# A change to a kernel

A Trainium2 kernel in raw Bass. Each change is traced through the code before it is run; then its result is given, and at the end why.

## The inputs

The reference program's inputs, by name, type and shape:

~~~text
x: float32 [8, 128, 256]
ctx_2048: float32 [8, 128, 256]
mask_BxS2_bk0: bool [8, 128]
L0_attn_Wq: float32 [256, 256]
L0_attn_bq: float32 [256]
L0_attn_Wk: float32 [256, 64]
L0_attn_bk: float32 [64]
L0_attn_Wv: float32 [256, 64]
L0_attn_bv: float32 [64]
L0_attn_Wo: float32 [64, 256]
L0_attn_bo: float32 [256]
L0_ffn_w_gate_up: float32 [1408, 256]
L0_ffn_w_down: float32 [256, 704]
~~~

## The kernel

This version passes the check below. Parts that the changes do not touch are left out, as marked.

~~~python
from contextlib import ExitStack
import numpy as np
import concourse.bass as bass
from concourse import mybir
F32 = mybir.dt.float32
F32R = mybir.dt.float32r
BF16 = mybir.dt.bfloat16
I16 = mybir.dt.int16
U8 = mybir.dt.uint8
ALU = mybir.AluOpType
ACT = mybir.ActivationFunctionType
AX = mybir.AxisListType
N_Q, N_KV = 16, 4
LN_EPS = 1e-5
QMAX = 127.0
Q_EPS = 1e-8
MASKED = -1e30
ATTENTION = (0, 1, 2, 3, 4)
FFN = (0, 1, 2, 3, 4, 5)
def rope_table(tokens, d):
    inv_freq = (1.0 / np.float32(10000.0) ** (np.arange(d // 2, dtype=np.float32) * np.float32(2.0) / np.float32(d)))
    emb = np.arange(tokens, dtype=np.float32)[:, None] * inv_freq.astype(np.float32)[None, :]
    cos, sin = np.cos(emb), np.sin(emb)
    return np.concatenate([cos, cos, -sin, sin], axis=1).astype(np.float32)
def decoder_layer(nc, x, ctx_in, mask, Wq, bq, Wk, bk, Wv, bv, Wo, bo, w_gu, w_down, rope, out):
    B, T, D = x.shape
    P = 128
    G = N_Q // N_KV
    H = N_KV
    DH = D // N_Q
    CKV = H * DH
    DC = D // P
    FF = w_down.shape[1]
    WT = 2 * FF // P
    FH = FF // 2
    FC = -(-FF // P)
    FL = FF - (FC - 1) * P
    QKV = 3 * CKV
    W1_FIRST = 4
    SELF_SCALE = 1.0 / float(np.sqrt(np.float32(DH)))
    CROSS_SCALE = 1.0 / float(np.sqrt(np.float32(D)))
    assert T == P and B % 2 == 0 and 2 * FF % P == 0 and FH <= 512 and WT == B + 3
    with ExitStack() as stack:
        def sb(name, shape, dt=F32):
            return stack.enter_context(nc.sbuf_tensor(name, shape, dt))
        ident = sb("ident", [P, P])
        ident_b = sb("ident_b", [P, P], BF16)
        causal = sb("causal", [P, H, T], BF16)
        ones = sb("ones", [P, P])
        ones_b = sb("ones_b", [3, P], BF16)
        exp_first = sb("exp_first", [1, 1])
        big_row = sb("big_row", [1, P], BF16)
        pow_exp = sb("pow_exp", [P, B])
        rope_sb = sb("rope_sb", [P, 4 * (DH // 2)])
        wq_raw = sb("wq_raw", [P, DC, D])
        wk_raw = sb("wk_raw", [P, DC, CKV])
        wqkv = sb("wqkv", [P, DC, QKV])
# ... lines 58 to 83 left out
        ln1_mv = sb("ln1_mv", [P, B, 2])
        ln1_var = sb("ln1_var", [P, B])
        ln1_negmean = sb("ln1_negmean", [P, B])
        ln1_affine = sb("ln1_affine", [P, B, 2])
        ln1_now = [sb(f"ln1_now{i}", [P, 2]) for i in range(2)]
        xn1 = [sb(f"xn1_{i}", [P, D]) for i in range(2)]
        xn1_T = sb("xn1_T", [P, DC, T])
        rot_cos = sb("rot_cos", [P, 2 * CKV])
        rot_sin = sb("rot_sin", [P, 2 * CKV])
        qk_rot = sb("qk_rot", [P, 2 * CKV])
        v_ones = [sb(f"v_ones{i}", [P, H, DH + 1]) for i in range(2)]
        head_block = sb("head_block", [CKV, H, T])
        qk_T = [sb(f"qk_T{i}", [CKV, 2, T]) for i in range(2)]
        k_block = [sb(f"k_block{i}", [CKV, H, T]) for i in range(2)]
        s_negmax = sb("s_negmax", [P, H])
        s_shifted = sb("s_shifted", [P, H, T])
        p_self = [sb(f"p_self{i}", [P, H, T]) for i in range(2)]
        p_self_T = sb("p_self_T", [P, H, T])
        y_rsum = sb("y_rsum", [P, H])
        y_aug = sb("y_aug", [P, CKV + 1])
        y_T = sb("y_T", [CKV + 1, T])
        x1_sum = sb("x1_sum", [P, 1])
        x1_negmean = [sb(f"x1_negmean{i}", [P, 1]) for i in range(2)]
# ... lines 107 to 139 left out
        h_amax = sb("h_amax", [P, 1])
        h_max_scaled = sb("h_max_scaled", [P, 1])
        h_scale = [sb(f"h_scale{i}", [P, 1]) for i in range(2)]
        h_scale_d = [sb(f"h_scale_d{i}", [P, 1]) for i in range(2)]
        h_inv = sb("h_inv", [P, 1])
        h_factor = [sb(f"h_factor{i}", [P, 1]) for i in range(2)]
        h_int = sb("h_int", [P, FF], I16)
        h_T = sb("h_T", [P, FC, T], BF16)
        ffn = [sb(f"ffn{i}", [P, D]) for i in range(2)]
        bank = [stack.enter_context(nc.psum_tensor(f"bank{i}", [P, 512], F32)) for i in range(8)]
        ps_lnw = bank[0]
        ps_qkv = bank[1]
        ps_c = bank[2]
        ps_s = bank[3]
        ps_p = bank[4]
        ps_y = bank[5]
        ps_xc = bank[6]
        ps_r = bank[7]
        YT0, YO0 = P, 2 * P
        ps_w2 = [bank[1], bank[3]]
        ps_w2_row = bank[4]
        ps_x = bank[0]
        ps_gate = [bank[1], bank[3]]
        ps_up = [bank[4], bank[5]]
        ps_h = bank[6]
        ps_d = bank[2]
        names = """waits_passed ident_zero ident_ready ident_b_ready causal_zero causal_ready const_ready pow_exp_ready
            wqkv_q wqkv_ready bias_q b_parts_ready excluded_ready any_valid_ready valid_psum valid_ready
            ln1_stats_done ln1_mv_done ln1_var_ready ln1_rstd_done ln1_ready exp_loaded b_step ln1_now_ready zeros_ready
            xn1_ready xn1_transposed xn1_T_ready qkv_done rot_cos_done rot_sin_done qk_ready v_ready
            qk_transposed qk_T_ready k_block_ready head_rows head_block_ready
            scores_done negmax_done shifted_ready p_ready p_transposed p_T_ready y_done y_rsum_done y_ready
            y_transposed y_T_ready attn_done x1_ready
            x1_negmean_done x1_sumsq_done ln2_var_done ln2_rstd_ready c_scale_ready xc_ready xc_transposed xc_T_ready
            cross_scores_done cross_negmax_done cross_bias_ready cross_p_ready cross_p_transposed cross_p_T_ready
            readout_done cross_rsum_done cross_factor_done x2_ready
            w1_amax_done w1_scale_done w1_inv_ready w1_int_ready w1_q_ready w1_transposed w1_hi_ready w1_lo_ready
            w2_amax_done w2_scale_done w2_inv_ready w2_int_ready w2_diag_ready w2_transposed w2_evacuated w2_T_ready
            w2_row_done w2_row_ready
            ln3_stats_done ln3_mv_done ln3_var_ready ln3_rstd_ready xn3_ready x_amax_done x_scale_done x_scale_h_ready x_inv_ready
            x_int_ready x_transposed x_T_ready gate_done up_done gate_ready up_ready hid_ready
# ... lines 181 to 183 left out
        s = {n: stack.enter_context(nc.semaphore(n)) for n in names}
        x_in_loaded = [stack.enter_context(nc.semaphore(f"x_in_loaded{i}")) for i in range(2)]
        ctx_loaded = [stack.enter_context(nc.semaphore(f"ctx_loaded{i}")) for i in range(2)]
        out_stored = [stack.enter_context(nc.semaphore(f"out_stored{i}")) for i in range(2)]
        def done(eng, name, j):
            eng.wait_ge(s[name], j + 1)
        def free(eng, name, j, back=1):
            if type(j) is int and j < back:
                return
            eng.wait_ge(s[name], j + 1 - back)
        def passed(eng):
            eng.sem_inc(s["waits_passed"], 1)
        def at(half, u, back):
            q = (u - back) // 2
            return 2 * half + (u - back), (u - back) % 2, half + q
        block = stack.enter_context(nc.Block())
        @block.sync
        def _(sp):
            def load_x(j, par):
                sp.dma_start(x_in[par][:, :], x[j]).then_inc(x_in_loaded[par], 16)
            def load_ctx(j, par):
                sp.dma_start(ctx_sb[par][:, :], ctx_in[j]).then_inc(ctx_loaded[par], 16)
            load_x(0, 0)
            sp.dma_start(b_raw[:, 0:D], bq.unsqueeze(0).to_broadcast([3, D])).then_inc(s["bias_loaded"], 16)
            sp.dma_start(b_raw[:, D:D + CKV], bk.unsqueeze(0).to_broadcast([3, CKV])).then_inc(s["bias_loaded"], 16)
            sp.dma_start(b_raw[:, D + CKV:D + 2 * CKV], bv.unsqueeze(0).to_broadcast([3, CKV])).then_inc(s["bias_loaded"], 16)
            sp.dma_start(wq_raw[:, :, :], Wq.rearrange("(c p) n -> p c n", p=P)).then_inc(s["wqkv_loaded"], 16)
            sp.dma_start(wk_raw[:, :, :], Wk.rearrange("(c p) n -> p c n", p=P)).then_inc(s["wqkv_loaded"], 16)
# ... lines 212 to 216 left out
            sp.dma_start(resid[:, :, :], x.rearrange("b t d -> t b d")).then_inc(s["resid_loaded"], 16)
            sp.dma_start(mask_row[:, :], mask.rearrange("b t -> (b t)").unsqueeze(0)).then_inc(s["mask_loaded"], 16)
            sp.dma_start(wo_aug[0:CKV, :], Wo).then_inc(s["wo_loaded"], 16)
            sp.dma_start(wo_aug[CKV:CKV + 1, :], bo.unsqueeze(0)).then_inc(s["wo_loaded"], 16)
            sp.dma_start(w1_raw[:, W1_FIRST:WT, :], w1_tiles[:, W1_FIRST:WT, :]).then_inc(s["w1_loaded"], 16)
            load_ctx(0, 0)
# ... lines 223 to 247 left out
        def _(pe):
            def transpose_xn1(half, u):
                k, par, n = at(half, u, 0)
                free(pe, "w1_lo_ready", 2 * k if type(k) is int and k < 3 else k + 3)
                done(pe, "xn1_ready", k)
                for c in range(DC):
                    last = nc.tensor.transpose(ps_lnw[:, c * T:(c + 1) * T], xn1[par][:, c * P:(c + 1) * P], ident[:, :])
                last.then_inc(s["xn1_transposed"], 1)
# ... lines 256 to 266 left out
                for c in range(DC):
                    last = nc.tensor.matmul(ps_qkv[:, 0:QKV], xn1_T[:, c, :], wqkv[:, c, :],
                                            start=False, stop=c == DC - 1)
                last.then_inc(s["qkv_done"], 1)
            def transpose_qk(half, u):
                k, _, _ = at(half, u, 0)
                done(pe, "qk_ready", k)
                passed(pe)
                for i in range(2):
                    last = nc.tensor.transpose(ps_qkv[0:CKV, D + i * T:D + (i + 1) * T],
                                               qk_rot[:, i * CKV:(i + 1) * CKV], ident[:, :])
                last.then_inc(s["qk_transposed"], 1)
            def self_scores(half, u):
                j, par, _ = at(half, u, 0)
                nc.tensor.matmul(ps_s[:, :], ident_b[:, :], causal[:, :, :], start=True, stop=False)
                done(pe, "k_block_ready", j)
                nc.tensor.matmul(ps_s[:, :], qk_T[par][:, 0, :], k_block[par][:, :, :],
                                 start=False, stop=True).then_inc(s["scores_done"], 1)
            def transpose_p(half, u):
                j, par, _ = at(half, u, 1)
                done(pe, "p_ready", j)
                for h in range(H):
                    last = nc.tensor.transpose(ps_p[:, h * T:(h + 1) * T], p_self[par][:, h, :], ident[:, :])
                last.then_inc(s["p_transposed"], 1)
            def weigh_values(half, u):
                j, par, _ = at(half, u, 1)
                done(pe, "p_T_ready", j)
                free(pe, "x1_ready", j)
                for h in range(H):
                    last = nc.tensor.matmul(ps_y[:, h * (DH + 1):(h + 1) * (DH + 1)], p_self_T[:, h, :],
                                            v_ones[par][:, h, :], start=True, stop=True)
                last.then_inc(s["y_done"], 1)
            def transpose_y(half, u):
                j, _, _ = at(half, u, 2)
                done(pe, "y_ready", j)
                nc.tensor.transpose(ps_y[0:CKV + 1, YT0:YT0 + T], y_aug[:, :], ident[:, :]).then_inc(s["y_transposed"], 1)
            def project_out(half, u):
                j, _, _ = at(half, u, 2)
                done(pe, "y_T_ready", j)
                nc.tensor.matmul(ps_y[:, YO0:YO0 + D], y_T[:, :], wo_aug[:, :],
                                 start=True, stop=True).then_inc(s["attn_done"], 1)
            def transpose_xc(half, u):
                j, par, n = at(half, u, 3)
                done(pe, "xc_ready", j)
                pe.wait_ge(ctx_loaded[par], 16 * (n + 1))
                for c in range(DC):
                    nc.tensor.transpose(ps_xc[:, c * T:(c + 1) * T], xc[par][:, c * P:(c + 1) * P], ident[:, :])
                for c in range(DC):
                    last = nc.tensor.transpose(ps_xc[:, D + c * T:D + (c + 1) * T],
                                               ctx_sb[par][:, c * P:(c + 1) * P], ident[:, :])
                last.then_inc(s["xc_transposed"], 1)
            def cross_scores(half, u):
                j, _, _ = at(half, u, 3)
                done(pe, "xc_T_ready", j)
                nc.tensor.matmul(ps_c[:, 0:T], big_row[0:1, :], excluded[0:1, bass.ds(j * T, T)], start=True, stop=False)
                for c in range(DC):
                    last = nc.tensor.matmul(ps_c[:, 0:T], xc_T[:, c, :], xc_T[:, DC + c, :],
                                            start=False, stop=c == DC - 1)
                last.then_inc(s["cross_scores_done"], 1)
            def transpose_cross_p(half, u):
                j, par, _ = at(half, u, 4)
                done(pe, "cross_p_ready", j)
                nc.tensor.transpose(ps_r[:, 0:T], p_cross[par][:, :], ident[:, :]).then_inc(s["cross_p_transposed"], 1)
            def readout(half, u):
                j, par, _ = at(half, u, 4)
                done(pe, "cross_p_T_ready", j)
                nc.tensor.matmul(ps_r[:, D:2 * D], p_cross_T[:, :], ctx_sb[par][:, :],
                                 start=True, stop=True).then_inc(s["readout_done"], 1)
            def attention_slot(half, u, stages=ATTENTION, tiles=()):
                if 2 in stages:
                    transpose_y(half, u)
                if 4 in stages:
                    transpose_cross_p(half, u)
                if 0 in stages:
                    transpose_xn1(half, u)
                if 2 in stages:
                    project_out(half, u)
                if 0 in stages:
                    project(half, u)
                if 3 in stages:
                    transpose_xc(half, u)
                if 1 in stages:
                    transpose_p(half, u)
                for o, par in tiles:
                    transpose_w1(o, par)
                if 0 in stages:
                    transpose_qk(half, u)
                if 4 in stages:
                    readout(half, u)
                if 3 in stages:
                    cross_scores(half, u)
                if 1 in stages:
                    weigh_values(half, u)
                if 0 in stages:
                    self_scores(half, u)
            def ps16(ps):
                return ps[:, :].bitcast(BF16)
# ... lines 364 to 367 left out
            pe.wait_ge(s["ident_b_ready"], 1)
            pe.wait_ge(s["causal_ready"], 1)
            attention_slot(0, 0, (0,), [(0, 0), (1, 1)])
            attention_slot(0, 1, (0, 1), [(2, 0), (3, 1)])
            pe.wait_ge(s["wo_loaded"], 32)
            attention_slot(1, 0, (0, 1, 2), [(4, 0), (5, 1)])
            pe.wait_ge(s["any_valid_ready"], 1)
            nc.tensor.matmul(ps_r[:, 0:B], ones[0:1, :], any_valid[0:1, :], start=True, stop=True).then_inc(s["valid_psum"], 1)
            pe.wait_ge(s["excluded_ready"], 1)
            attention_slot(1, 1, (0, 1, 2, 3), [(6, 0)])
# ... lines 378 to 391 left out
            nc.tensor.matmul(ps_w2_row[:, 0:D], ones[:, :], w2_diag[:, :, :],
                             start=True, stop=True).then_inc(s["w2_row_done"], 1)
            def transpose_x(half, u):
                k, par, _ = at(half, u, 0)
# ... lines 396 to 461 left out
        def _(act):
            def evacuate_xn1(half, u):
                k, _, _ = at(half, u, 0)
                done(act, "xn1_transposed", k)
                nc.scalar.copy(xn1_T[:, :, :], ps_lnw[:, 0:D].rearrange("p (c t) -> p c t", c=DC)).then_inc(s["xn1_T_ready"], 1)
            def upper_w1(o):
                done(act, "w1_transposed", o)
                nc.scalar.copy(w1_hi[:, :, bass.ds(o * P, P)],
                               ps_lnw[:, D:2 * D].rearrange("p (c t) -> p c t", c=DC)).then_inc(s["w1_hi_ready"], 1)
            def evacuate_qk(half, u):
                k, par, _ = at(half, u, 0)
                done(act, "qk_transposed", k)
                nc.scalar.copy(qk_T[par][:, :, :], ps_qkv[0:CKV, D:2 * D].rearrange("p (i t) -> p i t", i=2)).then_inc(s["qk_T_ready"], 1)
            def exp_self(half, u):
                j, par, _ = at(half, u, 1)
                done(act, "shifted_ready", j)
                nc.scalar.activation(p_self[par][:, :, :], s_shifted[:, :, :], ACT.Exp, scale=SELF_SCALE).then_inc(s["p_ready"], 1)
            def evacuate_p(half, u):
                j, _, _ = at(half, u, 1)
                done(act, "p_transposed", j)
                nc.scalar.copy(p_self_T[:, :, :], ps_p[:, :].rearrange("p (h t) -> p h t", h=H)).then_inc(s["p_T_ready"], 1)
            def evacuate_y(half, u):
                j, _, _ = at(half, u, 2)
                done(act, "y_transposed", j)
                nc.scalar.copy(y_T[:, :], ps_y[0:CKV + 1, YT0:YT0 + T]).then_inc(s["y_T_ready"], 1)
            def centre(half, u):
                j, par, _ = at(half, u, 2)
                done(act, "x1_negmean_done", j)
                nc.scalar.activation(xc[par][:, :], resid[:, j, :], ACT.Identity, bias=x1_negmean[par][:, 0:1]).then_inc(s["xc_ready"], 1)
            def square(half, u):
                j, par, _ = at(half, u, 2)
                nc.scalar.activation(x1_square[:, :], resid[:, j, :], ACT.Square, bias=x1_negmean[par][:, 0:1],
                                     accum_out=x1_sumsq[par][:, 0:1]).then_inc(s["x1_sumsq_done"], 1)
            def evacuate_xc(half, u):
                j, _, _ = at(half, u, 3)
                done(act, "xc_transposed", j)
                nc.scalar.copy(xc_T[:, :, :], ps_xc[:, :].rearrange("p (c t) -> p c t", c=2 * DC)).then_inc(s["xc_T_ready"], 1)
            def exp_cross(half, u):
                j, par, _ = at(half, u, 3)
                done(act, "cross_bias_ready", j)
                nc.scalar.activation(p_cross[par][:, :], ps_c[:, 0:T], ACT.Exp, bias=c_bias[:, 0:1], scale=c_scale[par][:, 0:1],
                                     accum_out=c_sum[par][:, 0:1]).then_inc(s["cross_p_ready"], 1)
            def evacuate_cross_p(half, u):
                j, _, _ = at(half, u, 4)
                done(act, "cross_p_transposed", j)
                nc.scalar.copy(p_cross_T[:, :], ps_r[:, 0:T]).then_inc(s["cross_p_T_ready"], 1)
            def quantise_w1(o, par):
                done(act, "w1_inv_ready", o)
                free(act, "w1_q_ready", o, 2)
                nc.scalar.mul(w1_int[par][:, :], w1_raw[:, o, :], w1_inv[par][:, 0:1]).then_inc(s["w1_int_ready"], 1)
            def attention_slot(half, u, stages=ATTENTION, tiles=()):
                if 2 in stages:
                    evacuate_y(half, u)
                if 4 in stages:
                    evacuate_cross_p(half, u)
                if 0 in stages:
                    evacuate_xn1(half, u)
                for o, par in tiles:
                    quantise_w1(o, par)
                if 1 in stages:
                    exp_self(half, u)
                if 3 in stages:
                    evacuate_xc(half, u)
                for o, par in tiles:
                    upper_w1(o)
                if 0 in stages:
                    evacuate_qk(half, u)
                if 1 in stages:
                    evacuate_p(half, u)
                if 2 in stages:
                    centre(half, u)
                    square(half, u)
                if 3 in stages:
                    exp_cross(half, u)
# ... lines 536 to 549 left out
            def quantise_h(half, u):
                j, par, _ = at(half, u, 3)
                free(act, "h_transposed", j)
                done(act, "h_factor_ready", j)
                nc.scalar.mul(h_int[:, :], hid[par][:, :], h_factor[par][:, 0:1]).then_inc(s["h_int_ready"], 1)
            def evacuate_x(half, u):
                j, _, _ = at(half, u, 1)
                free(act, "up_done", j)
                done(act, "x_transposed", j)
                nc.scalar.copy(x_int_T[:, :, :], ps_x[:, 0:D // 2].bitcast(I16).rearrange("p (c t) -> p c t", c=DC)).then_inc(s["x_T_ready"], 1)
            def silu_gate(half, u):
                j, par, _ = at(half, u, 1)
                done(act, "gate_done", j)
                for i in range(2):
                    last = nc.scalar.activation(gate[par][:, i, :], ps_gate[i][:, 0:FH], ACT.Silu, scale=x_scale[par][:, 0:1])
                last.then_inc(s["gate_ready"], 1)
            def evacuate_up(half, u):
                j, par, _ = at(half, u, 1)
                done(act, "up_done", j)
                for i in range(2):
                    last = nc.scalar.copy(up[par][:, i, :], ps_up[i][:, 0:FH])
                last.then_inc(s["up_ready"], 1)
            def quantise_x(half, u):
                j, par, _ = at(half, u, 0)
                done(act, "x_inv_ready", j)
                nc.scalar.mul(x_int[par][:, :], xn3[par][:, :], x_inv[par][:, 0:1]).then_inc(s["x_int_ready"], 1)
# ... lines 576 to 602 left out
        @block.vector
        def _(dve):
            def broadcast(ap, n):
                return ap.unsqueeze(2).to_broadcast([ap.shape[0], ap.shape[1], n])
            nc.vector.memset(ones[:, :], 1.0).then_inc(s["const_ready"], 1)
            nc.vector.memset(ones_b[:, :], 1.0).then_inc(s["const_ready"], 1)
            nc.vector.memset(big_row[:, :], -MASKED).then_inc(s["const_ready"], 1)
            nc.vector.memset(pow_exp[:, :], -0.5).then_inc(s["pow_exp_ready"], 1)
            nc.vector.memset(y_aug[:, :], 1.0)
            for i in range(2):
                last = nc.vector.memset(v_ones[i][:, :, :], 1.0)
            last.then_inc(s["zeros_ready"], 1)
            def stats_1(first, n, count):
                dve.wait_ge(s["ln1_stats_done"], n)
                for j in range(first, n):
                    last = nc.vector.bn_aggr(ln1_mv[:, j, :], ln1_stats[:, j, :])
                last.then_inc(s["ln1_mv_done"], 1)
                dve.wait_ge(s["ln1_mv_done"], count)
                nc.vector.tensor_scalar(ln1_negmean[:, first:n], ln1_mv[:, first:n, 0], -1.0, None, ALU.mult)
                nc.vector.tensor_scalar(ln1_var[:, first:n], ln1_mv[:, first:n, 1], LN_EPS, None, ALU.add).then_inc(s["ln1_var_ready"], 1)
            dve.wait_ge(x_in_loaded[0], 16)
            nc.vector.bn_stats(ln1_stats[:, 0, :], x_in[0][:, :]).then_inc(s["ln1_stats_done"], 1)
            stats_1(0, 1, 1)
            dve.wait_ge(s["ident_ready"], 1)
            nc.vector.tensor_copy(ident_b[:, :], ident[:, :]).then_inc(s["ident_b_ready"], 1)
            dve.wait_ge(s["bias_loaded"], 48)
            for h in range(H):
# ... lines 630 to 637 left out
            for i in range(2):
# ... lines 639 to 641 left out
                nc.vector.tensor_tensor(rests[i + 1][:, :], rests[i][:, :], b_upper[:, :], ALU.subtract).then_inc(s["b_step"], 1)
            nc.vector.tensor_scalar(b_sum[:, :], b_qkv[:, :], ident[0:3, 0:1], None, ALU.mult).then_inc(s["b_step"], 1)
            dve.wait_ge(s["b_step"], 6)
            nc.vector.scalar_tensor_tensor(b_sum[:, :], b_rest[0][:, :], ident[0:3, 1:2], b_sum[:, :], ALU.mult, ALU.add).then_inc(s["b_step"], 1)
            dve.wait_ge(s["b_step"], 7)
            nc.vector.scalar_tensor_tensor(b_parts[:, :], b_rest[1][:, :], ident[0:3, 2:3], b_sum[:, :],
                                           ALU.mult, ALU.add).then_inc(s["b_parts_ready"], 1)
            dve.wait_ge(s["wqkv_loaded"], 48)
            for c in range(DC):
# ... lines 651 to 657 left out
            last.then_inc(s["wqkv_ready"], 1)
            dve.wait_ge(x_in_loaded[1], 16)
            nc.vector.bn_stats(ln1_stats[:, 1, :], x_in[1][:, :]).then_inc(s["ln1_stats_done"], 1)
            stats_1(1, 2, 2)
            cos_hf = rope_sb[:, 0:DH].unsqueeze(1).to_broadcast([P, 2 * H, DH])
            sin_thf = rope_sb[:, DH:2 * DH].rearrange("p (t f) -> p t f", t=2)
            heads = ps_qkv[:, 0:2 * CKV].rearrange("p (h d) -> p h d", d=DH)
            swapped = ps_qkv[:, 0:2 * CKV].rearrange("p (h t f) -> p t h f", t=2, f=DH // 2)
            rs = rot_sin[:, :].rearrange("p (h t f) -> p t h f", t=2, f=DH // 2)
            def rotate_parts(half, u):
                k, par, _ = at(half, u, 0)
                done(dve, "qkv_done", k)
                nc.vector.tensor_tensor(rot_cos[:, :].rearrange("p (h d) -> p h d", d=DH), heads, cos_hf,
                                        ALU.mult).then_inc(s["rot_cos_done"], 1)
                for t in range(2):
                    last = nc.vector.tensor_tensor(rs[:, t], swapped[:, 1 - t],
                                                   sin_thf[:, t].unsqueeze(1).to_broadcast([P, 2 * H, DH // 2]), ALU.mult)
                last.then_inc(s["rot_sin_done"], 1)
                nc.vector.tensor_copy(v_ones[par][:, :, 0:DH],
                                      ps_qkv[:, 2 * CKV:QKV].rearrange("p (h d) -> p h d", h=H)).then_inc(s["v_ready"], 1)
            def rotate_sum(half, u):
                k, _, _ = at(half, u, 0)
                done(dve, "rot_sin_done", k)
                nc.vector.tensor_tensor(qk_rot[:, :], rot_cos[:, :], rot_sin[:, :], ALU.add).then_inc(s["qk_ready"], 1)
            scores = ps_s[:, :].rearrange("p (h t) -> p h t", h=H)
            def max_scores(half, u):
                j, _, _ = at(half, u, 1)
                done(dve, "scores_done", j)
                nc.vector.tensor_reduce(s_negmax[:, :], scores, AX.X, ALU.max, negate=True).then_inc(s["negmax_done"], 1)
            def shift_scores(half, u):
                j, _, _ = at(half, u, 1)
                done(dve, "negmax_done", j)
                free(dve, "p_ready", j)
                nc.vector.tensor_tensor(s_shifted[:, :, :], scores, broadcast(s_negmax[:, :], T), ALU.add).then_inc(s["shifted_ready"], 1)
            def invert_sum(half, u):
                j, _, _ = at(half, u, 1)
                y = ps_y[:, 0:H * (DH + 1)].rearrange("p (h e) -> p h e", h=H)
                done(dve, "y_done", j)
                nc.vector.reciprocal(y_rsum[:, :], y[:, :, DH]).then_inc(s["y_rsum_done"], 1)
            def normalise_y(half, u):
                j, _, _ = at(half, u, 1)
                y = ps_y[:, 0:H * (DH + 1)].rearrange("p (h e) -> p h e", h=H)
                done(dve, "y_rsum_done", j)
                nc.vector.tensor_tensor(y_aug[:, 0:CKV].rearrange("p (h d) -> p h d", h=H), y[:, :, 0:DH],
                                        broadcast(y_rsum[:, :], DH), ALU.mult).then_inc(s["y_ready"], 1)
            def residual_1(half, u):
                j, par, _ = at(half, u, 2)
                done(dve, "attn_done", j)
                nc.vector.scalar_tensor_tensor(resid[:, j, :], ps_y[:, YO0:YO0 + D], 1.0, resid[:, j, :], ALU.mult, ALU.add,
                                               accum_out=x1_sum[:, 0:1]).then_inc(s["x1_ready"], 1)
            def mean_1(half, u):
                j, par, _ = at(half, u, 2)
                done(dve, "x1_ready", j)
                nc.vector.tensor_scalar(x1_negmean[par][:, :], x1_sum[:, :], -1.0 / D, None, ALU.mult).then_inc(s["x1_negmean_done"], 1)
            def scale_cross(half, u):
                j, par, _ = at(half, u, 3)
                done(dve, "ln2_rstd_ready", j)
                nc.vector.tensor_scalar(c_scale[par][:, :], ln2_rstd[par][:, :], CROSS_SCALE, None, ALU.mult).then_inc(s["c_scale_ready"], 1)
            def max_cross(half, u):
                j, _, _ = at(half, u, 3)
                done(dve, "cross_scores_done", j)
                nc.vector.tensor_reduce(c_negmax[:, :], ps_c[:, 0:T], AX.X, ALU.max, negate=True).then_inc(s["cross_negmax_done"], 1)
            def bias_cross(half, u):
                j, par, _ = at(half, u, 3)
                done(dve, "cross_negmax_done", j)
                nc.vector.tensor_scalar(c_bias[:, :], c_negmax[:, :], c_scale[par][:, 0:1], None, ALU.mult).then_inc(s["cross_bias_ready"], 1)
            def invert_cross_sum(half, u):
                j, par, _ = at(half, u, 4)
                done(dve, "cross_p_ready", j)
                nc.vector.reciprocal(c_rsum[:, :], c_sum[par][:, :]).then_inc(s["cross_rsum_done"], 1)
            def factor_cross(half, u):
                j, _, _ = at(half, u, 4)
                done(dve, "cross_rsum_done", j)
                nc.vector.tensor_tensor(c_factor[:, :], c_rsum[:, :], valid[:, bass.ds(j, 1)], ALU.mult).then_inc(s["cross_factor_done"], 1)
            def residual_2(half, u):
                j, _, _ = at(half, u, 4)
                done(dve, "cross_factor_done", j)
                done(dve, "readout_done", j)
                nc.vector.scalar_tensor_tensor(resid[:, j, :], ps_r[:, D:2 * D], c_factor[:, 0:1], resid[:, j, :],
                                               ALU.mult, ALU.add).then_inc(s["x2_ready"], 1)
            def amax_w1(o, par):
                nc.vector.tensor_reduce(w1_amax[par][:, :], w1_raw[:, o, :], AX.X, ALU.max,
                                        apply_absolute_value=True).then_inc(s["w1_amax_done"], 1)
            def scale_w1(o, par):
                done(dve, "w1_amax_done", o)
                free(dve, "w1_q_ready", o, 2)
                nc.vector.tensor_scalar(w1_scale[par][:, :], w1_amax[par][:, :], 1.0 / QMAX, Q_EPS, ALU.mult, ALU.max).then_inc(s["w1_scale_done"], 1)
            def invert_w1(o, par):
                done(dve, "w1_scale_done", o)
                nc.vector.reciprocal(w1_inv[par][:, :], w1_scale[par][:, :]).then_inc(s["w1_inv_ready"], 1)
            def lower_w1(o):
                done(dve, "w1_hi_ready", o)
                nc.vector.tensor_tensor(w1_lo[:, :, bass.ds(o * P, P)], ps_lnw[:, D:2 * D].rearrange("p (c t) -> p c t", c=DC),
                                        w1_hi[:, :, bass.ds(o * P, P)].bitcast(F32), ALU.subtract).then_inc(s["w1_lo_ready"], 1)
            def attention_slot(half, u, stages=ATTENTION, tiles=()):
                for o, par in tiles:
                    amax_w1(o, par)
                for o, par in tiles:
                    scale_w1(o, par)
                for o, par in tiles:
                    invert_w1(o, par)
                if 1 in stages:
                    max_scores(half, u)
                    shift_scores(half, u)
                if 0 in stages:
                    rotate_parts(half, u)
                    rotate_sum(half, u)
                if 2 in stages:
                    residual_1(half, u)
                    mean_1(half, u)
                for o, par in tiles:
                    lower_w1(o)
                if 4 in stages:
                    invert_cross_sum(half, u)
                    factor_cross(half, u)
                    residual_2(half, u)
                if 3 in stages:
                    scale_cross(half, u)
                    max_cross(half, u)
                    bias_cross(half, u)
                if 1 in stages:
                    invert_sum(half, u)
                    normalise_y(half, u)
# ... lines 781 to 822 left out
            def stats_3(half, u):
                k, _, _ = at(half, u, 0)
                nc.vector.bn_stats(ln3_stats[:, :], resid[:, k, :]).then_inc(s["ln3_stats_done"], 1)
            def mean_var_3(half, u):
                k, _, _ = at(half, u, 0)
                done(dve, "ln3_stats_done", k)
                passed(dve)
                nc.vector.bn_aggr(ln3_mv[:, :], ln3_stats[:, :]).then_inc(s["ln3_mv_done"], 1)
            def var_eps_3(half, u):
                k, par, _ = at(half, u, 0)
                done(dve, "ln3_mv_done", k)
                nc.vector.tensor_scalar(ln3_var[par][:, :], ln3_mv[:, 1:2], LN_EPS, None, ALU.add).then_inc(s["ln3_var_ready"], 1)
# ... lines 835 to 841 left out
            def keep_x_scale(half, u):
                j, par, _ = at(half, u, 2)
                done(dve, "x_scale_done", j)
                nc.vector.tensor_copy(x_scale_h[par][:, :], x_scale[par][:, :]).then_inc(s["x_scale_h_ready"], 1)
            def scale_x(half, u):
                k, par, _ = at(half, u, 0)
                done(dve, "x_amax_done", k)
                free(dve, "gate_ready", k, 2)
                nc.vector.tensor_scalar(x_scale[par][:, :], x_amax[:, :], 1.0 / QMAX, Q_EPS, ALU.mult, ALU.max).then_inc(s["x_scale_done"], 1)
            def invert_x_scale(half, u):
                k, par, _ = at(half, u, 0)
                done(dve, "x_scale_done", k)
                nc.vector.reciprocal(x_inv[par][:, :], x_scale[par][:, :]).then_inc(s["x_inv_ready"], 1)
            def scale_h(half, u):
# ... lines 856 to 861 left out
                done(dve, "h_max_done", j)
                nc.vector.tensor_scalar(h_scale[par][:, :], h_max_scaled[:, :], 1.0 / QMAX, Q_EPS, ALU.mult, ALU.max).then_inc(s["h_scale_done"], 1)
            def invert_h_scale(half, u):
                j, par, _ = at(half, u, 3)
                done(dve, "h_scale_done", j)
                nc.vector.reciprocal(h_inv[:, :], h_scale[par][:, :]).then_inc(s["h_inv_done"], 1)
            def factor_h(half, u):
                j, par, _ = at(half, u, 3)
                done(dve, "h_inv_done", j)
                nc.vector.tensor_tensor(h_factor[par][:, :], h_inv[:, :], x_scale_h[par][:, :], ALU.mult).then_inc(s["h_factor_ready"], 1)
            def evacuate_h(half, u):
                j, par, _ = at(half, u, 4)
# ... lines 874 to 880 left out
            def scale_down(half, u):
# ... lines 882 to 885 left out
                nc.vector.scalar_tensor_tensor(ffn[par][:, :], ps_d[:, 0:D], h_scale_d[par][:, 0:1], w2_scale_row[:, :],
                                               ALU.mult, ALU.mult).then_inc(s["ffn_ready"], 1)
            def ffn_slot(half, u, stages=FFN):
                if 0 in stages:
# ... lines 890 to 909 left out
                if 2 in stages:
                    scale_h(half, u)
            dve.wait_ge(s["x2_ready"], 4)
            ffn_slot(0, 0, (0,))
            attention_slot(B // 2 + 1, 0, (3, 4))
# ... lines 915 to 928 left out
        @block.gpsimd
        def _(pool):
            nc.gpsimd.memset(ident[:, :], 0.0).then_inc(s["ident_zero"], 1)
            pool.wait_ge(s["ident_zero"], 1)
            nc.gpsimd.affine_select(out=ident[:, :], in_=ident[:, :], compare_op=ALU.not_equal, fill=1.0, base=0,
                                    pattern=[[-1, P]], channel_multiplier=1).then_inc(s["ident_ready"], 1)
            nc.gpsimd.memset(causal[:, :, :], 0.0).then_inc(s["causal_zero"], 1)
            pool.wait_ge(s["causal_zero"], 1)
            nc.gpsimd.affine_select(out=causal[:, :, :], in_=causal[:, :, :], compare_op=ALU.is_ge, fill=MASKED, base=0,
                                    pattern=[[0, H], [-1, T]], channel_multiplier=1).then_inc(s["causal_ready"], 1)
            nc.gpsimd.memset(head_block[:, :, :], 1.0).then_inc(s["head_rows"], 1)
            pool.wait_ge(s["head_rows"], 1)
            nc.gpsimd.affine_select(out=head_block[:, :, :], in_=head_block[:, :, :], compare_op=ALU.is_ge, fill=0.0,
                                    base=0, pattern=[[-DH, H], [0, T]], channel_multiplier=1).then_inc(s["head_rows"], 1)
            pool.wait_ge(s["head_rows"], 2)
            nc.gpsimd.affine_select(out=head_block[:, :, :], in_=head_block[:, :, :], compare_op=ALU.is_ge, fill=0.0,
                                    base=DH - 1, pattern=[[DH, H], [0, T]], channel_multiplier=-1).then_inc(s["head_block_ready"], 1)
            def rstd_1(first, n, count):
                pool.wait_ge(s["ln1_var_ready"], count)
                nc.gpsimd.tensor_tensor(ln1_affine[:, first:n, 0], ln1_var[:, first:n], pow_exp[:, first:n], ALU.pow).then_inc(s["ln1_rstd_done"], 1)
                pool.wait_ge(s["ln1_rstd_done"], count)
                nc.gpsimd.tensor_tensor(ln1_affine[:, first:n, 1], ln1_negmean[:, first:n], ln1_affine[:, first:n, 0], ALU.mult).then_inc(s["ln1_ready"], 1)
                pool.wait_ge(s["ln1_ready"], count)
            def norm_1(half, u):
                k, par, n = at(half, u, 0)
                nc.gpsimd.tensor_copy(ln1_now[par][:, :], ln1_affine[:, k, :]).then_inc(s["ln1_now_ready"], 1)
                done(pool, "ln1_now_ready", k)
                pool.wait_ge(x_in_loaded[par], 16 * (n + 1))
                passed(pool)
                nc.gpsimd.tensor_scalar(xn1[par][:, :], x_in[par][:, :], ln1_now[par][:, 0:1], ln1_now[par][:, 1:2],
                                        ALU.mult, ALU.add).then_inc(s["xn1_ready"], 1)
            def block_keys(half, u):
                k, par, _ = at(half, u, 0)
                done(pool, "qk_T_ready", k)
                nc.gpsimd.tensor_tensor(k_block[par][:, :, :], qk_T[par][:, 1, :].unsqueeze(1).to_broadcast([CKV, H, T]),
                                        head_block[:, :, :], ALU.mult).then_inc(s["k_block_ready"], 1)
            def rstd_2(half, u):
                j, par, _ = at(half, u, 3)
                done(pool, "x1_sumsq_done", j)
                passed(pool)
                nc.gpsimd.tensor_scalar(ln2_var[par][:, :], x1_sumsq[par][:, :], 1.0 / D, LN_EPS, ALU.mult, ALU.add).then_inc(s["ln2_var_done"], 1)
                done(pool, "ln2_var_done", j)
                nc.gpsimd.tensor_tensor(ln2_rstd[par][:, :], ln2_var[par][:, :], pow_exp[:, 0:1], ALU.pow).then_inc(s["ln2_rstd_ready"], 1)
            def rescale_w1(o, par):
                done(pool, "w1_int_ready", o)
                free(pool, "w1_transposed", o, 2)
                passed(pool)
                nc.gpsimd.tensor_scalar(w1_q[par][:, :], w1_int[par][:, :], w1_scale[par][:, 0:1], 1.0,
                                        ALU.mult, ALU.mult).then_inc(s["w1_q_ready"], 1)
            def attention_slot(half, u, stages=ATTENTION, tiles=()):
                if 0 in stages:
                    norm_1(half, u)
                if 3 in stages:
                    rstd_2(half, u)
                for o, par in tiles:
                    rescale_w1(o, par)
                if 0 in stages:
                    block_keys(half, u)
            pool.wait_ge(s["pow_exp_ready"], 1)
            rstd_1(0, 1, 1)
            pool.wait_ge(s["head_block_ready"], 1)
            attention_slot(0, 0, (0,), [(0, 0), (1, 1)])
            rstd_1(1, 2, 2)
            attention_slot(0, 1, (0, 1), [(2, 0), (3, 1)])
            rstd_1(2, B, 3)
            attention_slot(1, 0, (0, 1, 2), [(4, 0), (5, 1)])
            attention_slot(1, 1, (0, 1, 2, 3), [(6, 0)])
            with pool.Fori(2, B // 2) as half:
                for u in (0, 1):
                    attention_slot(half, u, tiles=[(2 * half + u + 3, 1 - u)])
            attention_slot(B // 2, 0, (1, 2, 3, 4))
            attention_slot(B // 2, 1, (2, 3, 4))
            def rstd_3(half, u):
                k, par, _ = at(half, u, 0)
                done(pool, "ln3_var_ready", k)
                nc.gpsimd.tensor_tensor(ln3_rstd[par][:, :], ln3_var[par][:, :], pow_exp[:, 0:1], ALU.pow).then_inc(s["ln3_rstd_ready"], 1)
            def hidden(half, u):
                j, par, _ = at(half, u, 2)
                done(pool, "up_ready", j)
                free(pool, "h_int_ready", j, 2)
                nc.gpsimd.tensor_tensor(hid[par][:, :].rearrange("p (i f) -> p i f", i=2), gate[par][:, :, :], up[par][:, :, :],
                                        ALU.mult).then_inc(s["hid_ready"], 1)
            def add_residual(half, u):
                j, par, n = at(half, u, 5)
                done(pool, "ffn_ready", j)
                nc.gpsimd.tensor_tensor(resid[:, j, :], ffn[par][:, :], resid[:, j, :], ALU.add).then_inc(s["y_out_ready"], 1)
            def ffn_slot(half, u, stages=FFN):
                if 0 in stages:
# ... lines 1017 to 1037 left out
_INS = ["x", "ctx_2048", "mask_BxS2_bk0", "L0_attn_Wq", "L0_attn_bq", "L0_attn_Wk", "L0_attn_bk", "L0_attn_Wv",
        "L0_attn_bv", "L0_attn_Wo", "L0_attn_bo", "L0_ffn_w_gate_up", "L0_ffn_w_down"]
def kernel(**inputs):
# ... lines 1041 to 1046 left out
    for name in _INS:
        a = _np.ascontiguousarray(inputs[name])
        arrays[f"in_{name}"] = a
        args.append(nc.dram_tensor(f"in_{name}", a.shape, _mybir.dt.from_np(a.dtype), kind="ExternalInput").ap())
    B, T, D = inputs["x"].shape
    a = rope_table(T, D // N_Q)
    arrays["rope"] = a
    args.append(nc.dram_tensor("rope", a.shape, _mybir.dt.from_np(a.dtype), kind="ExternalInput").ap())
    args.append(nc.dram_tensor("out_x", (B, T, D), _mybir.dt.float32, kind="ExternalOutput").ap())
# ... lines 1056 to 1058 left out
~~~

## The check

Each version is built for the chip and then run in the instruction-level simulator with its race detector on. The run must end, and the outputs must be finite and agree with the reference within bounds. A version can fail by a data race, a semaphore race, a deadlock, NaN or inf, wrong values, a read of memory that it has not written, or a refusal by the build. The simulator fills memory that was never written with NaN and refuses most reads of bytes that still belong to an earlier tile.

## Change 1, to the kernel above

~~~diff
--- before.py
+++ after.py
@@ -36,6 +36,7 @@
     FC = -(-FF // P)
     FL = FF - (FC - 1) * P
     QKV = 3 * CKV
+    HP = P // H
     W1_FIRST = 4
     SELF_SCALE = 1.0 / float(np.sqrt(np.float32(DH)))
     CROSS_SCALE = 1.0 / float(np.sqrt(np.float32(D)))
@@ -45,7 +46,7 @@
             return stack.enter_context(nc.sbuf_tensor(name, shape, dt))
         ident = sb("ident", [P, P])
         ident_b = sb("ident_b", [P, P], BF16)
-        causal = sb("causal", [P, H, T], BF16)
+        causal = sb("causal", [P, 2, T], BF16)
         ones = sb("ones", [P, P])
         ones_b = sb("ones_b", [3, P], BF16)
         exp_first = sb("exp_first", [1, 1])
@@ -90,11 +91,9 @@
         xn1_T = sb("xn1_T", [P, DC, T])
         rot_cos = sb("rot_cos", [P, 2 * CKV])
         rot_sin = sb("rot_sin", [P, 2 * CKV])
-        qk_rot = sb("qk_rot", [P, 2 * CKV])
+        qk_rot = sb("qk_rot", [P, 2, H, HP])
         v_ones = [sb(f"v_ones{i}", [P, H, DH + 1]) for i in range(2)]
-        head_block = sb("head_block", [CKV, H, T])
-        qk_T = [sb(f"qk_T{i}", [CKV, 2, T]) for i in range(2)]
-        k_block = [sb(f"k_block{i}", [CKV, H, T]) for i in range(2)]
+        qk_T = [sb(f"qk_T{i}", [P, 2, T]) for i in range(2)]
         s_negmax = sb("s_negmax", [P, H])
         s_shifted = sb("s_shifted", [P, H, T])
         p_self = [sb(f"p_self{i}", [P, H, T]) for i in range(2)]
@@ -146,29 +145,29 @@
         h_int = sb("h_int", [P, FF], I16)
         h_T = sb("h_T", [P, FC, T], BF16)
         ffn = [sb(f"ffn{i}", [P, D]) for i in range(2)]
-        bank = [stack.enter_context(nc.psum_tensor(f"bank{i}", [P, 512], F32)) for i in range(8)]
+        ps_s = stack.enter_context(nc.psum_tensor("ps_s", [P, 2, 512], F32))
+        bank = [stack.enter_context(nc.psum_tensor(f"bank{i}", [P, 512], F32)) for i in range(6)]
         ps_lnw = bank[0]
         ps_qkv = bank[1]
-        ps_c = bank[2]
-        ps_s = bank[3]
-        ps_p = bank[4]
-        ps_y = bank[5]
-        ps_xc = bank[6]
-        ps_r = bank[7]
+        ps_p = bank[2]
+        ps_y = bank[3]
+        ps_xc = bank[4]
+        ps_r = bank[5]
+        ps_c = ps_r[:, T:2 * T]
         YT0, YO0 = P, 2 * P
-        ps_w2 = [bank[1], bank[3]]
-        ps_w2_row = bank[4]
+        ps_w2 = [ps_s[:, 0], ps_s[:, 1]]
+        ps_w2_row = bank[2]
         ps_x = bank[0]
-        ps_gate = [bank[1], bank[3]]
-        ps_up = [bank[4], bank[5]]
-        ps_h = bank[6]
-        ps_d = bank[2]
+        ps_gate = [ps_s[:, 0], ps_s[:, 1]]
+        ps_up = [bank[1], bank[2]]
+        ps_h = bank[4]
+        ps_d = bank[3]
         names = """waits_passed ident_zero ident_ready ident_b_ready causal_zero causal_ready const_ready pow_exp_ready
             wqkv_q wqkv_ready bias_q b_parts_ready excluded_ready any_valid_ready valid_psum valid_ready
             ln1_stats_done ln1_mv_done ln1_var_ready ln1_rstd_done ln1_ready exp_loaded b_step ln1_now_ready zeros_ready
             xn1_ready xn1_transposed xn1_T_ready qkv_done rot_cos_done rot_sin_done qk_ready v_ready
-            qk_transposed qk_T_ready k_block_ready head_rows head_block_ready
-            scores_done negmax_done shifted_ready p_ready p_transposed p_T_ready y_done y_rsum_done y_ready
+            qk_transposed qk_T_ready
+            head_scored scores_done negmax_done shifted_ready p_ready p_transposed p_T_ready y_done y_rsum_done y_ready
             y_transposed y_T_ready attn_done x1_ready
             x1_negmean_done x1_sumsq_done ln2_var_done ln2_rstd_ready c_scale_ready xc_ready xc_transposed xc_T_ready
             cross_scores_done cross_negmax_done cross_bias_ready cross_p_ready cross_p_transposed cross_p_T_ready
@@ -273,15 +272,21 @@
                 done(pe, "qk_ready", k)
                 passed(pe)
                 for i in range(2):
-                    last = nc.tensor.transpose(ps_qkv[0:CKV, D + i * T:D + (i + 1) * T],
-                                               qk_rot[:, i * CKV:(i + 1) * CKV], ident[:, :])
+                    last = nc.tensor.transpose(ps_qkv[:, D + i * T:D + (i + 1) * T],
+                                               qk_rot[:, i], ident[:, :])
                 last.then_inc(s["qk_transposed"], 1)
             def self_scores(half, u):
                 j, par, _ = at(half, u, 0)
-                nc.tensor.matmul(ps_s[:, :], ident_b[:, :], causal[:, :, :], start=True, stop=False)
-                done(pe, "k_block_ready", j)
-                nc.tensor.matmul(ps_s[:, :], qk_T[par][:, 0, :], k_block[par][:, :, :],
-                                 start=False, stop=True).then_inc(s["scores_done"], 1)
+                for b in range(2):
+                    nc.tensor.matmul(ps_s[:, b, 0:2 * T], ident_b[:, :], causal[:, :, :], start=True, stop=False)
+                done(pe, "qk_T_ready", j)
+                for n, h in enumerate((0, 2, 1, 3)):
+                    if n >= 2:
+                        pe.wait_ge(s["head_scored"], 2 * j + n - 1)
+                    rows = slice(h * HP, h * HP + DH)
+                    last = nc.tensor.matmul(ps_s[:, h // 2, (h % 2) * T:(h % 2 + 1) * T], qk_T[par][rows, 0, :],
+                                            qk_T[par][rows, 1, :], start=False, stop=n >= 2)
+                    last.then_inc(s["head_scored" if n < 2 else "scores_done"], 1)
             def transpose_p(half, u):
                 j, par, _ = at(half, u, 1)
                 done(pe, "p_ready", j)
@@ -318,6 +323,7 @@
             def cross_scores(half, u):
                 j, _, _ = at(half, u, 3)
                 done(pe, "xc_T_ready", j)
+                free(pe, "x2_ready", j)
                 nc.tensor.matmul(ps_c[:, 0:T], big_row[0:1, :], excluded[0:1, bass.ds(j * T, T)], start=True, stop=False)
                 for c in range(DC):
                     last = nc.tensor.matmul(ps_c[:, 0:T], xc_T[:, c, :], xc_T[:, DC + c, :],
@@ -471,7 +477,7 @@
             def evacuate_qk(half, u):
                 k, par, _ = at(half, u, 0)
                 done(act, "qk_transposed", k)
-                nc.scalar.copy(qk_T[par][:, :, :], ps_qkv[0:CKV, D:2 * D].rearrange("p (i t) -> p i t", i=2)).then_inc(s["qk_T_ready"], 1)
+                nc.scalar.copy(qk_T[par][:, :, :], ps_qkv[:, D:2 * D].rearrange("p (i t) -> p i t", i=2)).then_inc(s["qk_T_ready"], 1)
             def exp_self(half, u):
                 j, par, _ = at(half, u, 1)
                 done(act, "shifted_ready", j)
@@ -609,6 +615,7 @@
             nc.vector.memset(big_row[:, :], -MASKED).then_inc(s["const_ready"], 1)
             nc.vector.memset(pow_exp[:, :], -0.5).then_inc(s["pow_exp_ready"], 1)
             nc.vector.memset(y_aug[:, :], 1.0)
+            nc.vector.memset(qk_rot[:, :, :, :], 0.0)
             for i in range(2):
                 last = nc.vector.memset(v_ones[i][:, :, :], 1.0)
             last.then_inc(s["zeros_ready"], 1)
@@ -664,6 +671,8 @@
             heads = ps_qkv[:, 0:2 * CKV].rearrange("p (h d) -> p h d", d=DH)
             swapped = ps_qkv[:, 0:2 * CKV].rearrange("p (h t f) -> p t h f", t=2, f=DH // 2)
             rs = rot_sin[:, :].rearrange("p (h t f) -> p t h f", t=2, f=DH // 2)
+            def by_head(rot):
+                return rot[:, :].rearrange("p (i h d) -> p i h d", i=2, h=H)
             def rotate_parts(half, u):
                 k, par, _ = at(half, u, 0)
                 done(dve, "qkv_done", k)
@@ -678,17 +687,19 @@
             def rotate_sum(half, u):
                 k, _, _ = at(half, u, 0)
                 done(dve, "rot_sin_done", k)
-                nc.vector.tensor_tensor(qk_rot[:, :], rot_cos[:, :], rot_sin[:, :], ALU.add).then_inc(s["qk_ready"], 1)
-            scores = ps_s[:, :].rearrange("p (h t) -> p h t", h=H)
+                nc.vector.tensor_tensor(qk_rot[:, :, :, 0:DH], by_head(rot_cos), by_head(rot_sin), ALU.add).then_inc(s["qk_ready"], 1)
+            scores = ps_s[:, :, 0:2 * T].rearrange("p b (h t) -> p b h t", h=2)
+            def by_bank(ap):
+                return ap.rearrange("p (b h) t -> p b h t", b=2)
             def max_scores(half, u):
                 j, _, _ = at(half, u, 1)
-                done(dve, "scores_done", j)
-                nc.vector.tensor_reduce(s_negmax[:, :], scores, AX.X, ALU.max, negate=True).then_inc(s["negmax_done"], 1)
+                dve.wait_ge(s["scores_done"], 2 * j + 2)
+                nc.vector.tensor_reduce(s_negmax[:, :].rearrange("p (b h) -> p b h", b=2), scores, AX.X, ALU.max, negate=True).then_inc(s["negmax_done"], 1)
             def shift_scores(half, u):
                 j, _, _ = at(half, u, 1)
                 done(dve, "negmax_done", j)
                 free(dve, "p_ready", j)
-                nc.vector.tensor_tensor(s_shifted[:, :, :], scores, broadcast(s_negmax[:, :], T), ALU.add).then_inc(s["shifted_ready"], 1)
+                nc.vector.tensor_tensor(by_bank(s_shifted[:, :, :]), scores, by_bank(broadcast(s_negmax[:, :], T)), ALU.add).then_inc(s["shifted_ready"], 1)
             def invert_sum(half, u):
                 j, _, _ = at(half, u, 1)
                 y = ps_y[:, 0:H * (DH + 1)].rearrange("p (h e) -> p h e", h=H)
@@ -935,14 +946,7 @@
             nc.gpsimd.memset(causal[:, :, :], 0.0).then_inc(s["causal_zero"], 1)
             pool.wait_ge(s["causal_zero"], 1)
             nc.gpsimd.affine_select(out=causal[:, :, :], in_=causal[:, :, :], compare_op=ALU.is_ge, fill=MASKED, base=0,
-                                    pattern=[[0, H], [-1, T]], channel_multiplier=1).then_inc(s["causal_ready"], 1)
-            nc.gpsimd.memset(head_block[:, :, :], 1.0).then_inc(s["head_rows"], 1)
-            pool.wait_ge(s["head_rows"], 1)
-            nc.gpsimd.affine_select(out=head_block[:, :, :], in_=head_block[:, :, :], compare_op=ALU.is_ge, fill=0.0,
-                                    base=0, pattern=[[-DH, H], [0, T]], channel_multiplier=1).then_inc(s["head_rows"], 1)
-            pool.wait_ge(s["head_rows"], 2)
-            nc.gpsimd.affine_select(out=head_block[:, :, :], in_=head_block[:, :, :], compare_op=ALU.is_ge, fill=0.0,
-                                    base=DH - 1, pattern=[[DH, H], [0, T]], channel_multiplier=-1).then_inc(s["head_block_ready"], 1)
+                                    pattern=[[0, 2], [-1, T]], channel_multiplier=1).then_inc(s["causal_ready"], 1)
             def rstd_1(first, n, count):
                 pool.wait_ge(s["ln1_var_ready"], count)
                 nc.gpsimd.tensor_tensor(ln1_affine[:, first:n, 0], ln1_var[:, first:n], pow_exp[:, first:n], ALU.pow).then_inc(s["ln1_rstd_done"], 1)
@@ -957,11 +961,6 @@
                 passed(pool)
                 nc.gpsimd.tensor_scalar(xn1[par][:, :], x_in[par][:, :], ln1_now[par][:, 0:1], ln1_now[par][:, 1:2],
                                         ALU.mult, ALU.add).then_inc(s["xn1_ready"], 1)
-            def block_keys(half, u):
-                k, par, _ = at(half, u, 0)
-                done(pool, "qk_T_ready", k)
-                nc.gpsimd.tensor_tensor(k_block[par][:, :, :], qk_T[par][:, 1, :].unsqueeze(1).to_broadcast([CKV, H, T]),
-                                        head_block[:, :, :], ALU.mult).then_inc(s["k_block_ready"], 1)
             def rstd_2(half, u):
                 j, par, _ = at(half, u, 3)
                 done(pool, "x1_sumsq_done", j)
@@ -982,11 +981,8 @@
                     rstd_2(half, u)
                 for o, par in tiles:
                     rescale_w1(o, par)
-                if 0 in stages:
-                    block_keys(half, u)
             pool.wait_ge(s["pow_exp_ready"], 1)
             rstd_1(0, 1, 1)
-            pool.wait_ge(s["head_block_ready"], 1)
             attention_slot(0, 0, (0,), [(0, 0), (1, 1)])
             rstd_1(1, 2, 2)
             attention_slot(0, 1, (0, 1), [(2, 0), (3, 1)])
~~~

### Trace

1. Diff, in order.
   - `HP = P // H` is added. `causal` becomes `[P, 2, T]`.
   - `qk_rot` becomes `[P, 2, H, HP]`, `qk_T` grows to P partitions, and `head_block` and `k_block` go.
   - PSUM: `ps_s` is one tensor of two banks, plus six single banks. `ps_c` becomes columns T:2T of `ps_r`. `ps_w2`, `ps_gate`, `ps_up`, `ps_h` and `ps_d` are remapped.
   - Semaphores: `k_block_ready`, `head_rows` and `head_block_ready` go; `head_scored` comes.
   - PE: `transpose_qk` covers 128 rows, `self_scores` becomes two mask and four head matmuls, and `cross_scores` gains `free(pe, "x2_ready", j)`.
   - ACT: `evacuate_qk` reads all partitions.
   - DVE: a memset of `qk_rot`, a per-head `rotate_sum`, and 4-D views in `max_scores` and `shift_scores`.
   - Pool: the head mask work and `block_keys` go.

2. Sizes. `ps_qkv[:, D:2 * D]` split into two blocks of T=128 gives D=256 and DC=2. Then DH=16, H=4, CKV=64, QKV=192, HP=32. PSUM holds 2+6=8 banks, each 512 fp32. SBUF shrinks: about 2 KiB of `head_block`, 4 KiB of `k_block` and 512 bytes of `causal` go, while `qk_rot` grows from 512 to 1024 bytes.

3. Are the padded columns of `qk_rot` written before they are read? `nc.vector.memset(qk_rot[:, :, :, :], 0.0)` writes all 256 columns. `rotate_sum` then writes 16 of each 32. PE reads after `qk_ready`, incremented by a later DVE instruction; the DVE queue is strict FIFO. Between the memset and the first sum DVE also waits on its own later increments, such as `ln1_stats_done`. Head h of Q lands at 32h..32h+15, and K does likewise in block i=1.

4. Can `rotate_sum(k+1)` overwrite `qk_rot` while the transposes of k read it? It follows `rot_sin_done`, hence `qkv_done` of k+1, and that matmul follows the transposes on PE, which completes in program order. Closed. The transpose input `qk_rot[:, i]` is a contiguous 128-element row seen as (4, 32); its output is 128 partitions by 128 columns. Element counts match.

5. Row tiles in `self_scores`. The order is (0, 2, 1, 3), at partitions 0, 64, 32, 96 and banks 0, 1, 0, 1. The Trainium skill's PSUM page says different row tiles must not write one bank at once and software must order them. For j=0: head 0 raises `head_scored` to 1 and head 2 to 2; head 1 waits for 2·0+2-1=1, head 3 for 2. For j=5: the value begins at 10, and the waits are 11 and 12. For j=7: 15 and 16. Increments come from ordered PE instructions, so each threshold names one completion. Heads 0 and 2 may overlap, in separate banks, and so may 2 and 1. All starts are multiples of 32.

6. Mask then head, no wait between: is that a collision? The mask uses all 128 rows, so it is not another 32-row tile of the same tiling mode. `cross_scores` has the same form in reverse, K=1 and then K=128, but that alone is weak support. The documented collision concerns different row tiles of one mode, which this is not, and matmuls start and complete in program order.

7. Accumulation bits. Each bank gets `start=True` once, over columns 0:256, setting bits there. Heads add with `start=False` to 128 columns each. The first two heads have `stop=False`, but `last_mm` has no effect on the hardware. Values are the mask plus one head's q·k, K=16. The old block mask gave the same sum.

8. `scores_done` now counts two per j. `max_scores` waits 2j+2: 2 for j=0, 16 for j=7. Head 3 is last and head 1 completes before it. The reduce reads (2, 2, 128) with steps 512, 128, 1: three free dimensions. `shift_scores` uses three as well; the Vector form takes 3-D patterns, with partitions carried separately. Only one input is in PSUM, and a multi-bank read is allowed. Head 2b+h maps to `s_negmax` column 2b+h and to the same block of `s_shifted`.

9. Can the next mask write `ps_s` while DVE reads it? Before `self_scores(j)`, PE runs `weigh_values(j-1)`, which waits `p_T_ready`, hence `p_ready` and `shifted_ready` of j-1. Closed.

10. The removed `block_keys` carried `k_block_ready`, which implied `qk_T_ready`. PE now waits on `qk_T_ready` itself, so `ps_qkv` is evacuated before a later project. `qk_T[par]` is rewritten two trips later, after a PE transpose that follows the old head matmuls. Closed.

11. Bank 5 now holds cross scores, transposed probabilities and readout. `cross_scores(j)` waits `x2_ready >= j`, so `residual_2(j-1)` has finished reading. `readout(j-1)` waited for `cross_p_T_ready`, so ACT's read is over. `transpose_cross_p(j)` waits `cross_p_ready(j)`, after both `max_cross` and `exp_cross`. Each accumulation group is contiguous on PE, so no start flag breaks one.

12. For j=0 in slot (1, 1), `free` returns early. Does the `ps_r[:, 0:B]` matmul's reader collide? Its line is left out. A DVE reader ahead of that slot precedes `qk_ready` of k=3, which PE awaits before `cross_scores(0)`; a DVE reader behind the slot follows `max_cross(0)`, which waits for those scores. On ACT, `xc_T_ready` and `exp_cross` give the same bracketing. Columns 0:B are not overwritten by scores at 128:256.

13. Does the new wait make a cycle? `residual_2(j-1)` needs `readout(j-1)`, issued before `cross_scores(j)` in the slot. DVE's earlier work needs w1 transposes and `project`, also issued before. At j=7, `residual_2(6)` precedes `max_cross(7)` on DVE, which already had to follow PE there. No cycle in the printed order.

14. Remapped FFN banks. `ps_d` takes `ps_y`'s bank, whose last reader is `residual_1(7)`, before any down product. `ps_h` takes the `ps_xc` bank, evacuated before FFN stage 3. `ps_gate` still equals `ps_w2`. `ps_w2[0]` moves from the QKV bank to a score bank; the w2 transposes are left out, though the other one was already in the score bank and had to follow the last shift. The order of the first cannot be read from print.

15. Weighing. No printed line gives a fault. The riskiest new access is the cross-score write into `ps_r`'s bank, closed by `free(pe, "x2_ready", j)` and the `cross_p_ready` wait; the row tiles are closed by `head_scored`. What remains is the unseen placement of the first w2 transpose, and builder acceptance of the 3-D transpose operand. A pass is forecast.

Verdict before the run: it passes the check (chance of passing: 83 in 100).

### Result

The version passed the check.

## Why change 1 passed

A near version failed with a data race:

~~~text
PsumBankConflict: PSUM bank conflict (core 0): DVE READ(bank5) and the earlier PE WRITE(bank5) both use PSUM bank 7, partitions 0-31, and nothing orders them: the earlier instruction is PE instruction #124 and engine DVE is only synchronized with PE instructions through #123.
Prior Instruction I-405 :  PE Matmult out=[dt.float32@bank5_set+128:[[512, 128], [1, 128]]] in=[dt.bfloat16@excluded_set:R[PE_tmp_403][[1024, 1], [1, 128]], dt.bfloat16@big_row_set:[[128, 1], [1, 128]]] start_tensor_calc=True stop_tensor_calc=False tile_size=(32, 128) tile_position=(0, 0) 
[cut]
~~~

From that version to this one:

~~~diff
--- before.py
+++ after.py
@@ -324,4 +324,5 @@
                 j, _, _ = at(half, u, 3)
                 done(pe, "xc_T_ready", j)
+                free(pe, "x2_ready", j)
                 nc.tensor.matmul(ps_c[:, 0:T], big_row[0:1, :], excluded[0:1, bass.ds(j * T, T)], start=True, stop=False)
                 for c in range(DC):
~~~

The riskiest place is the bank that `ps_c = ps_r[:, T:2 * T]` now shares. In one slot PE issues `readout(j-1)`, whose product DVE reads in `residual_2`, and then `cross_scores(j)`. The columns are disjoint (256 up, against 128:256), but the message applies a bank rule. The Trainium skill's PSUM page says the same: two engines on one bank and quadrant collide whatever the columns.

The near version lacked only `free(pe, "x2_ready", j)`. Its message names the `big_row`/`excluded` matmul at `bank5_set+128`, PE instruction #124, with DVE synchronized only through #123. The DVE instruction is not printed. It is likely `residual_2(j-1)`, since `done(dve, "readout_done", j)` covers PE work only up to the readout just ahead, while `max_cross` waits for `cross_scores_done`.

With the line, PE waits for `x2_ready >= j`, so `residual_2(j-1)` has finished. For j=0 no earlier `residual_2` exists. The wait closes no cycle in the printed order: `readout(j-1)` is issued before it, and DVE runs `residual_2(j-1)` before `max_cross(j)`. The kernel before the change needed no such wait, because `ps_c` was `bank[2]` and `ps_r` was `bank[7]`.

The row tiles are held apart by `head_scored`; removing those waits was not run.

The trace in hindsight. Step 11 decided it: `x2_ready >= j` puts `residual_2(j-1)` before the scores, and step 13 showed that the wait makes no cycle. Recounted: `head_scored` waits are 1 and 2 for j=0, 11 and 12 for j=5, 15 and 16 for j=7; `scores_done` reaches 2 and 16.

Steps 12 and 14 rested partly on left-out lines: the reader of `ps_r[:, 0:B]`, the w2 transposes and the FFN products. Step 14 also gave no check of the new `ps_up` banks. The pass settles, for the build and simulator, the doubts about the first w2 transpose and the transpose operand `qk_rot[:, i]`. It does not settle step 6, mask then head in one bank, for the chip.

To carry over. When a change moves two PSUM tensors with separate banks into one, check each engine's reads of one against PE's writes of the other, even at disjoint columns, and find the wait that makes PE hold back until the read is complete.
